# A change to a kernel

A Trainium2 kernel in raw Bass. Each change is traced through the code before it is run; then its result is given, and at the end why.

## The inputs

From the reference program:

~~~python
kernel_name = 'mk_macaron_d2_jaxref_r8_0cad33'
~~~

The reference program's inputs, by name, type and shape:

~~~text
L0_attn_x: float32 [4, 256, 512]
L0_attn_wq: float32 [512, 512]
L0_attn_wk: float32 [512, 128]
L0_attn_wv: float32 [512, 128]
L0_attn_wo: float32 [512, 512]
L0_ffn_gate_w: float32 [8, 512]
L0_ffn_base_w: float32 [512, 512]
L0_ffn_base_b: float32 [512]
L0_ffn_lora_A: float32 [8, 16, 512]
L0_ffn_lora_B: float32 [8, 512, 16]
L1_attn_in_proj_w: float32 [18560, 512]
L1_attn_conv_w: float32 [10240, 1, 4]
L1_attn_conv_b: float32 [10240]
L1_attn_dt_bias: float32 [128]
L1_attn_D: float32 [128]
L1_attn_norm_w: float32 [8192]
L1_attn_out_proj_w: float32 [512, 8192]
L1_ffn_W_gate: float32 [1376, 512]
L1_ffn_W_up: float32 [1376, 512]
L1_ffn_W_down: float32 [512, 1376]
~~~

## The kernel

This version passes the check below. Parts that the changes do not touch are left out, as marked.

~~~python
from contextlib import ExitStack
import numpy as np
import concourse.bass as bass
from concourse import mybir
ALU = mybir.AluOpType
ACT = mybir.ActivationFunctionType
F32 = mybir.dt.float32
F32R = mybir.dt.float32r
BF16 = mybir.dt.bfloat16
AX = mybir.AxisListType
P = 128
B, S, D = 4, 256, 512
KC = D // P
# ... lines 14 to 18 left out
NH, NKV, HD = 32, 8, 16
# ... lines 20 to 22 left out
MH, MP, NG, NST = 128, 64, 8, 128
INTER = MH * MP
TPG = INTER // NG // P
# ... lines 26 to 35 left out
def build(nc, x_in, w0_in, b0_in, lb_in, wqkv_in, wo_in, fa_in, fb_in, ma_in, mb_in, dtw_in, chp_in, cst_in, out):
# ... lines 37 to 48 left out
    xTh = place("xTh", [P, KC, NT * P], F32R)
    xTl = place("xTl", [P, KC, NT * P], F32R)
# ... lines 51 to 65 left out
    wqh = place("wqh", [P, KC, NQKV], F32R, slotA_at)
    wql = place("wql", [P, KC, NQKV], F32R, slotA_at + KC * NQKV * 4)
    woh = place("woh", [P, KC, D], F32R, slotB_at)
    wol = place("wol", [P, KC, D], F32R, slotB_at + KC * D * 4)
    oT_at = top[0]
    worh = place("wo_raw", [P, KC, D], F32)
# ... lines 72 to 74 left out
    w0h = place("w0h", [P, KC, W0], F32R)
    w0l = place("w0l", [P, KC, W0], F32R)
# ... lines 77 to 92 left out
    w0raw = place("w0raw", [P, KC, W0], F32, kT_at)
# ... lines 94 to 128 left out
    wqraw = place("wqraw", [P, KC, NQKV], F32, wq_at)
# ... lines 130 to 146 left out
    ctok = place("ctok", [P, NT, MH], F32)
# ... lines 148 to 163 left out
    eb = place("eb", [P, 2, 2, NT + B, P], F32)
# ... lines 165 to 181 left out
    def sem(name):
        return ctx.enter_context(nc.semaphore(name))
    x_in_s = [sem(f"x_loaded{t}") for t in range(NT)]
    cst_in_s = sem("constants_loaded")
    chp_s = sem("params_loaded")
    w0_s = [sem(f"w0_loaded{kc}") for kc in range(KC)]
    lb_s, wq_s, wo_s, b0_s = (sem(n) for n in ("lb_loaded", "wqkv_loaded", "wo_loaded", "b0_loaded"))
    wres_hi, wres_lo = sem("resident_hi"), sem("resident_lo")
    w0_hi, w0_lo = sem("w0_hi"), sem("w0_lo")
    const_b = sem("bf16_constants")
    pads = sem("pads_cleared")
    x_new = sem("x_tile_updated")
    ln_var, ln_rstd, ln_norm, ln_tp, ln_hi, ln_lo = (
        sem(n) for n in ("ln_variance", "ln_rstd", "ln_normalized", "ln_transposed", "ln_hi", "ln_lo"))
    dve_step = sem("dve_step")
    act_step = sem("act_step")
    l0_bias, l0_mm, l0_max, l0_exp, l0_lw = (sem(n) for n in ("l0_bias", "l0_products", "l0_max", "l0_exp", "l0_lw"))
    l0_lwt, l0_lwhi, l0_lwlo, l0_lora = (sem(n) for n in ("l0_lw_transposed", "l0_lw_hi", "l0_lw_lo", "l0_lora"))
    a_proj, a_v, a_rope, a_qkt, a_qt, a_kt = (
        sem(n) for n in ("a_projected", "a_v_ready", "a_rope_ready", "a_qk_transposed", "a_qT_ready", "a_kT_ready"))
    a_qh, a_ql, a_kh, a_kl, a_pt2, a_tr2 = (
        sem(n) for n in ("a_q_hi", "a_q_lo", "a_k_hi", "a_k_lo", "a_probsT_second_ready", "a_second_transposed"))
    a_s, a_nm, a_exp, a_rc, a_p, a_tr, a_pt, a_pv, a_ohi, a_olo, a_o = (
        sem(n) for n in ("a_scores", "a_negmax", "a_exp", "a_recip", "a_probs", "a_probs_transposed", "a_probsT_ready",
                         "a_pv", "a_out_hi", "a_out_lo", "a_out_projected"))
    rawA_s = [sem(f"rawA_loaded{i}") for i in range(SLOTA)]
    rawB_s = [sem(f"rawB_loaded{i}") for i in range(SLOTB)]
    A_hi, A_lo, B_hi, B_lo = (sem(n) for n in ("wA_hi", "wA_lo", "wB_hi", "wB_lo"))
    f_gu, f_g, f_h, f_hh, f_hl = (
        sem(n) for n in ("f_gate_up", "f_silu", "f_hidden", "f_hidden_hi", "f_hidden_lo"))
    m_dtp, m_dts, m_dtd, m_dtt, m_dA, m_cst, m_csf, m_end, m_u, m_wdt, m_erow, m_ctt, m_ctok, m_scr = (
        sem(n) for n in ("m_dt_product", "m_dt_act", "m_dt_ready", "m_dt_transposed", "m_dA", "m_cumsum", "m_cs_ready",
                         "m_to_chunk_end", "m_chunk_end_decay", "m_end_weights", "m_start_decay", "m_cs_transposed",
                         "m_cs_tokens", "m_scratch_written"))
    m_dttok = sem("m_dt_tokens")
    m_in, m_acc, m_tap, m_conv, m_gate = (
        sem(n) for n in ("m_in_product", "m_conv_start", "m_conv_taps", "m_conv_silu", "m_gate_silu"))
    m_cb, m_cbm, m_exp, m_s, m_tr, m_xdt = (
        sem(n) for n in ("m_cb_product", "m_cb_masked", "m_exp", "m_s", "m_x_transposed", "m_xdt"))
    m_rows = [sem(f"m_rows_loaded{i}") for i in range(2)]
    m_y, m_yx, m_yg, m_yhi, m_ylo, m_sq, m_ss, m_out, m_osum = (
        sem(n) for n in ("m_y", "m_y_skip", "m_y_gated", "m_y_hi", "m_y_lo", "m_sq", "m_sumsq", "m_out_product",
                         "m_out_summed"))
    m_sqt = sem("m_square")
    m_lsq = sem("m_last_square")
    m_second = sem("m_second_ends_loaded")
# ... lines 228 to 233 stand in the diff
    m_par = sem("m_params")
    out_s = sem("out_stored")
    XB = [0, 0, 8, 16, 24, 24 + NT * NG]
    A0M = 2 * 2 * NF
    A0G = A0M + 1
    NA_G = 2 + 2 * TPG
    A0F = A0G + NG * NA_G
    B0G = 2 * NF
    B0F = B0G + NG * TPG
# ... lines 243 to 299 left out
    def _(sp):
# ... lines 301 to 303 left out
        for kc in range(KC):
# ... lines 305 to 312 left out
        def load_A(n, src, g=0, per=0):
            slot, m = n % SLOTA, n - SLOTA
            if g == 0 and A0G <= m < A0G + 4:
                sp.wait_ge(m_in, chunk_count(0, 2 * (m - A0G) + 1))
            elif A0G <= m and n < A0F + SLOTA:
                sp.wait_ge(m_in, g * (2 * per) + 2 * (m - A0G) + 2)
            elif m == A0M:
                sp.wait_ge(m_dtp, 2)
            elif m >= 0:
                sp.wait_ge(f_gu, m + 1 if m < A0M else 4 * NF + m - A0F + 1)
            sp.dma_start(rawA[:, slot, :], src).then_inc(rawA_s[slot], 16)
        def load_B(n, src, g=0, per=0):
# ... lines 325 to 327 left out
            elif m >= B0G or per:
                sp.wait_ge(m_out, g * (NT * per // 2) + OB + NT * ((m - B0G) // 2 + 1))
            elif m >= 0:
                sp.wait_ge(m_out, m + 1)
            sp.dma_start(rawB[:, slot, :], src).then_inc(rawB_s[slot], 16)
        def swiglu_loads(a0, b0, first):
            if first:
# ... lines 335 to 338 left out
            for h in range(2):
                for f in range(NF):
                    for u in range(2):
                        n = (h * NF + f) * 2 + u
                        if first or n >= 4:
                            load_A(a0 + n, fa_in[f, u])
                    load_B(b0 + h * NF + f, fb_in[f])
        def mamba_A(i, g):
            src = ma_in[g * NA_G + i] if isinstance(g, int) else ma_in[bass.ds(g * NA_G + i, 1)].squeeze(0)
            load_A(A0G + i, src, g, NA_G)
# ... lines 349 to 351 left out
        def mamba_rows(v, g):
# ... lines 353 to 356 left out
            sp.dma_start(eb[:, v % 2, :, :, :], scr[h].partition_broadcast(P)).then_inc(m_rows[v % 2], 16)
        def step(v, g, last=False):
# ... lines 359 to 370 left out
        def first_rows(p):
# ... lines 372 to 375 left out
            sp.dma_start(eb[:, 0, :, rows, :], scr[0:2, rows, :].partition_broadcast(P)).then_inc(m_first[p], 16)
            for h in range(2):
                sp.dma_start(eb[:, 0, h, NT + 2 * p:NT + 2 * p + 2, :],
                             scr[h, last, :].partition_broadcast(P)).then_inc(m_first[p], 16)
# ... lines 380 to 384 left out
        sp.dma_start(eb[:, 1, :, 0:NT, :], scr[2:4, 0:NT, :].partition_broadcast(P)).then_inc(m_rows[1], 16)
        for h in range(2):
            sp.dma_start(eb[:, 1, h, NT:NT + B, :],
# ... lines 388 to 406 left out
    def _(pool):
# ... lines 408 to 413 left out
        def split_lo(k, lo, raw, hi):
            pool.wait_ge(wres_hi, k + 1)
            nc.gpsimd.tensor_tensor(lo, raw, hi.bitcast(F32), ALU.subtract).then_inc(wres_lo, 1)
# ... lines 417 to 419 left out
        pool.wait_ge(w0_lo, KC)
# ... lines 421 to 441 left out
        def key_lo(b, j):
# ... lines 443 to 451 left out
            nc.gpsimd.tensor_tensor(kk[rows, 1, :, j, :], kT[rows, :, b * S:(b + 1) * S],
                                    kk[rows, 0, :, j, :].bitcast(F32), ALU.subtract).then_inc(a_kl, 1)
        for t in range(NT):
# ... lines 455 to 460 left out
            nc.gpsimd.tensor_tensor(qk[:, t % 2, 0:NH, HD:2 * HD].bitcast(F32R), qs[:, t % 2, :, :],
                                    qk[:, t % 2, 0:NH, 0:HD], ALU.subtract).then_inc(a_ql, 1)
# ... lines 463 to 472 left out
        for n in range(16 * B):
# ... lines 474 to 478 left out
            elif b + 1 < B and 4 <= s < 8:
# ... lines 480 to 485 left out
        def lo_A(n, g=0, per=0):
            pool.wait_ge(A_hi, g * per + n + 1)
            slot = n % SLOTA
            nc.gpsimd.tensor_tensor(wAl[:, slot, :], rawA[:, slot, :], wAh[:, slot, :].bitcast(F32),
                                    ALU.subtract).then_inc(A_lo, 1)
        def lo_B(n, g=0, per=0):
            pool.wait_ge(B_hi, g * per + n + 1)
            slot = n % SLOTB
            nc.gpsimd.tensor_tensor(wBl[:, slot, :], rawB[:, slot, :], wBh[:, slot, :].bitcast(F32),
                                    ALU.subtract).then_inc(B_lo, 1)
# ... lines 496 to 522 left out
        def square(v, g, p):
            pool.wait_ge(m_yg, 2 * (g * TPG + v) + p + 1 + FREE)
            half = slice(512 * p, 512 * p + 512)
            y = gt[:, v % 2, half]
            if v == 0:
                pool.wait_ge(m_ss, g + FREE)
                nc.gpsimd.tensor_tensor(sq[:, half], y, y, ALU.mult).then_inc(m_sq, 1)
            else:
                k = g * 2 * (TPG - 1) + 2 * (v - 1) + p + 1
                pool.wait_ge(m_sq, 2 * (g * TPG + v) + p + FREE)
# ... lines 533 to 538 stand in the diff
                                    ALU.pow).then_inc(m_rstd, 1)
        def step(v, g, last=False, first=False):
            for i in step_tiles(v, last):
                lo_A(A0G + i, g, NA_G)
            if last and v == TPG - 2:
                for u in range(4):
                    lo_A(A0F + u)
            if v % 2 == 1:
                lo_B(B0G + v + 1, g, TPG)
                lo_B(B0G + v + 2, g, TPG)
            if v == 0 and not first:
# ... lines 550 to 553 left out
            square(v, g, 1)
        def last_rstd(p):
            pool.wait_ge(m_var, NG + p + FREE)
            tiles = slice(4 * p, 4 * p + 4)
            nc.gpsimd.tensor_tensor(rstd[:, tiles], ss[:, tiles], cst[:, C_POW:C_POW + 4],
                                    ALU.pow).then_inc(m_rstd, 1)
        def finish():
            last_rstd(0)
            for t in range(AHEAD):
# ... lines 563 to 569 stand in the diff
        step(0, 0, first=True)
        step(1, 0)
        for g in range(NG - 1):
            for v in range(2, TPG):
                step(v, g)
            step(0, g + 1)
            step(1, g + 1)
        for v in range(2, TPG - 1):
            step(v, NG - 1, last=True)
# ... lines 579 to 581 left out
    def _(act):
        def layer_hi(k, t, bank):
            act.wait_ge(ln_tp, 8 * k + t + 1)
            nc.scalar.activation(xTh[:, :, t * P:(t + 1) * P], ps[:, bank, :].rearrange("p (k t) -> p k t", k=KC),
                                 ACT.Copy).then_inc(ln_hi, 1)
        def normalise(k, t):
# ... lines 588 to 591 left out
            nc.scalar.activation(work[:, a, :], x[:, t, :], ACT.Identity, bias=bsh[:, a:a + 1],
                                 scale=brs[:, a:a + 1]).then_inc(ln_norm, 1)
# ... lines 594 to 603 left out
        layer_hi(0, 0, 1)
# ... lines 605 to 609 left out
        def hi_A(n, g=0, per=0):
            act.wait_ge(rawA_s[n % SLOTA], g * (16 * per // SLOTA) + after_slot_fill(n, SLOTA))
            nc.scalar.activation(wAh[:, n % SLOTA, :], rawA[:, n % SLOTA, :], ACT.Copy).then_inc(A_hi, 1)
# ... lines 613 to 627 left out
        def experts(i, k):
            def head_hi(t):
                layer_hi(*ln_tile(k, t), head_bank(*ln_tile(k, t)))
# ... lines 631 to 636 left out
            def gate_exp(t):
                act.wait_ge(l0_max, 8 * i + t + 1)
                nc.scalar.activation(e2[:, t % 2, :], v8[:, t % 2, 0:1], ACT.Exp, bias=v8[:, t % 2, 1:2],
                                     scale=-1.0).then_inc(l0_exp, 1)
            for t in range(NT):
# ... lines 642 to 656 left out
                if i == 1 and 1 <= t <= 4:
                    hi_A(t - 1)
# ... lines 659 to 681 left out
        def queries(t):
            act.wait_ge(a_qkt, t + 1)
            for m in range(2):
                nc.scalar.activation((xTh, xTl)[m][:, :, t * P:(t + 1) * P],
# ... lines 686 to 688 left out
        for t in range(1, NT):
            if AHEAD <= t + 1 < NT:
                layer_hi(1, t + 1, 0)
            values(t)
            if t == 1:
                layer_hi(1, 3, 0)
# ... lines 695 to 698 left out
        def exps(n, h):
# ... lines 700 to 703 left out
            for i, j in enumerate(heads):
                last = nc.scalar.activation(
                    probs(n)[:, 0:wide // P, j, :],
                    ps[:, score_bank(m), i * wide:(i + 1) * wide].rearrange("p (c k) -> p c k", k=P), ACT.Exp,
# ... lines 708 to 710 left out
        for n in range(N + LAG + 2):
# ... lines 712 to 720 left out
            elif n == N + 3:
                normalise(2, 1)
            elif n == N + 4:
                layer_hi(2, 0, head_bank(2, 0))
# ... lines 725 to 732 left out
            if n < 16 * B:
# ... lines 734 to 736 left out
                elif n == 3:
# ... lines 738 to 749 left out
        def swiglu(i, k, a0, b0):
            steps = ln_steps(i, k)
            for s in range(2 * NF):
                n = 2 * NF * i + s
                if s + 2 < 2 * NF or i == 0:
                    hi_A(a0 + 2 * (s + 2))
                    hi_A(a0 + 2 * (s + 2) + 1)
# ... lines 757 to 762 left out
                if s in steps:
                    layer_hi(*steps[s], 2 - 2 * (n % 2))
# ... lines 765 to 779 left out
        def fetch_starts(to, g, n):
            heads = slice(2 * TPG * g, 2 * TPG * g + n) if isinstance(g, int) else bass.ds(g * (2 * TPG), n)
            nc.scalar.activation(to[:, :, :], ctok[:, :, heads], ACT.Copy).then_inc(m_par, 1)
# ... lines 783 to 785 left out
        def conv_start(g, c, slot):
            n = conv_index(g, c)
            act.wait_ge(m_in, chunk_count(g, c))
            if n >= 6:
                act.wait_ge(m_conv, n - 1)
            elif n == 5:
                act.wait_ge(ln_tp, 40)
            nc.scalar.activation(conv_acc(g, c), ps[:, chunk_bank(g, c), :], ACT.Identity,
                                 bias=param(slot, c // 2, 4),
                                 scale=param(slot, c // 2, 3)).then_inc(m_acc, 1)
# ... lines 796 to 808 left out
        def gate_silu(g, c):
            v = (c // 2 - 2) // 2
            act.wait_ge(m_in, chunk_count(g, c))
            if not (isinstance(g, int) and g * TPG + v < 2):
                act.wait_ge(m_ylo, 2 * (g * TPG + v - 1) + FREE)
                act.wait_ge(m_sq, 2 * (g * TPG + v - 1) + FREE)
            nc.scalar.activation(gt[:, v % 2, 512 * (c % 2):512 * (c % 2) + 512], ps[:, chunk_bank(g, c), :],
                                 ACT.Silu).then_inc(m_gate, 1)
        def spans(v, g, p):
# ... lines 818 to 835 stand in the diff
            act.wait_ge(m_out, g * (NT * TPG // 2) + OB + NT * (v // 2) - 4 + 4 * p)
            half = slice(512 * p, 512 * p + 512)
            nc.scalar.activation(yTh[:, v % 2, half], gt[:, v % 2, half], ACT.Copy,
                                 scale=param(0, 2 + 2 * v, 6)).then_inc(m_yhi, 1)
        def step(v, g, last=False, first=False):
            gn, todo = step_chunks(v, g, last)
            conv = [c for c in todo if c < 4 or (c // 2) % 2 == 0]
            gate = [c for c in todo if c not in conv]
            slot = 0
# ... lines 845 to 847 left out
            for i in tiles[:len(tiles) // 2]:
                hi_A(A0G + i, g, NA_G)
            ending = last and v == TPG - 2
            if ending:
                hi_A(A0F)
                hi_A(A0F + 1)
            if v == 0:
                fetch_params(0, g)
                fetch_starts(gc0, g, 2 * TPG)
                act.wait_ge(m_par, 6 * (g + 1) + 3)
            elif v == TPG - 1:
                slot = 1
                fetch_params(1, g + 1)
# ... lines 861 to 868 stand in the diff
            if ending:
                hi_A(A0F + 2)
                hi_A(A0F + 3)
            if len(conv) > 2:
                conv_silu(gn, conv[0])
                conv_start(gn, conv[2], slot)
                conv_silu(gn, conv[1])
                conv_start(gn, conv[3], slot)
                y_hi(g, v, 0)
                y_hi(g, v, 1)
                conv_silu(gn, conv[2])
                conv_start(gn, conv[4], slot)
                conv_silu(gn, conv[3])
                conv_start(gn, conv[5], slot)
                spans(*vn, 1)
                conv_silu(gn, conv[4])
                conv_silu(gn, conv[5])
            else:
                spans(*vn, 1)
                conv_silu(gn, conv[0])
                conv_silu(gn, conv[1])
                if ending:
                    decay_exp(*vn, 0)
                    decay_exp(*vn, 1)
                y_hi(g, v, 0)
            gate_silu(gn, gate[0])
# ... lines 895 to 901 stand in the diff
                decay_exp(*vn, 1)
            if v % 2 == 1:
                hi_B(B0G + v + 1, g, TPG)
                hi_B(B0G + v + 2, g, TPG)
        def finish():
            for p in range(2):
                y_hi(NG - 1, TPG - 1, p)
                nc.scalar.activation(xdt[:, 4 * p:4 * p + 4, :].rearrange("p t q -> p (t q)"),
                                     gt[:, (TPG - 1) % 2, 512 * p:512 * p + 512], ACT.Square).then_inc(m_lsq, 1)
            hi_B(B0F)
            normalise(5, 0)
            for t in range(1, AHEAD):
                normalise(5, t)
                layer_hi(5, t - 1, YBANK[(t - 1) % 2])
            layer_hi(5, AHEAD - 1, YBANK[(AHEAD - 1) % 2])
        def dt_act(p, i):
            cols = slice(512 * p, 512 * p + 512)
            if i == 0:
                act.wait_ge(m_dtp, p + 1)
                nc.scalar.activation(dts[:, 0, cols], ps[:, (3, 6)[p], :], ACT.Identity,
                                     bias=chp[:, CP_DT:CP_DT + 1]).then_inc(m_dts, 1)
                return
            act.wait_ge(m_dts, 4 * p + i)
            if i == 1:
                nc.scalar.activation(dts[:, 1, cols], dts[:, 0, cols], ACT.Abs).then_inc(m_dts, 1)
            elif i == 2:
                nc.scalar.activation(dts[:, 2, cols], dts[:, 1, cols], ACT.Exp, scale=-1.0).then_inc(m_dts, 1)
            else:
                nc.scalar.activation(dts[:, 1, cols], dts[:, 2, cols], ACT.Ln, bias=1.0).then_inc(m_dts, 1)
        def dt_tokens(p):
            act.wait_ge(m_dtt, p + 1)
            nc.scalar.activation(dtt[:, 4 * p:4 * p + 4, :], ps[:, (7, 6)[p], :].rearrange("p (t h) -> p t h", t=4),
                                 ACT.Copy).then_inc(m_dttok, 1)
        def running_sums(p):
            act.wait_ge(m_cst, p + 1)
            nc.scalar.activation(csf[:, 4 * p:4 * p + 4, :], ps[:, 4, :].rearrange("p (t l) -> p t l", t=4),
                                 ACT.Copy).then_inc(m_csf, 1)
        def token_sums(p):
            act.wait_ge(m_ctt, p + 1)
            nc.scalar.activation(ctok[:, 4 * p:4 * p + 4, :], ps[:, 7, :].rearrange("p (t h) -> p t h", t=4),
                                 ACT.Copy).then_inc(m_ctok, 1)
        def end_sums(p):
            act.wait_ge(m_end, p + 1)
            nc.scalar.activation(wdt[:, 2 * p:2 * p + 2, :],
                                 ps[:, YBANK[p], 0:2 * P].rearrange("p (b h) -> p b h", b=2),
                                 ACT.Copy).then_inc(m_ends, 1)
        def end_decays():
            act.wait_ge(m_ends, 2)
            nc.scalar.activation(wdt[:, :, :], wdt[:, :, :], ACT.Exp).then_inc(m_u, 1)
        def second_exp():
            act.wait_ge(m_second, 32)
# ... lines 953 to 958 stand in the diff
        fetch_params(1, 0)
        act.wait_ge(m_par, 2)
        conv_start(0, 0, 1)
        hi_A(A0M + 4)
        hi_A(A0M + 5)
        layer_hi(4, 4, 4)
# ... lines 965 to 992 stand in the diff
        end_sums(0)
        end_sums(1)
        conv_silu(0, 4)
# ... lines 996 to 1007 stand in the diff
        act.sem_inc(m_yhi, FREE)
        step(0, 0, first=True)
        step(1, 0, first=True)
        for g in range(NG - 1):
            for v in range(2, TPG):
                step(v, g)
            step(0, g + 1)
            step(1, g + 1)
        for v in range(2, TPG - 1):
# ... lines 1017 to 1020 left out
    def _(dve):
# ... lines 1022 to 1035 left out
        def layer_norm(k, t):
# ... lines 1037 to 1040 left out
            nc.vector.tensor_scalar(work[:, s, :], x[:, t, :], bmv[:, s, 0:1], brs[:, s:s + 1],
                                    ALU.subtract, ALU.mult).then_inc(ln_norm, 1)
# ... lines 1043 to 1049 left out
        def layer_lo(k, t, bank):
            dve.wait_ge(ln_hi, 8 * k + t + 1)
            cols = slice(t * P, (t + 1) * P)
            nc.vector.tensor_tensor(xTl[:, :, cols], ps[:, bank, :].rearrange("p (k t) -> p k t", k=KC),
                                    xTh[:, :, cols].bitcast(F32), ALU.subtract).then_inc(ln_lo, 1)
        def layer(k, first, end, bank, update=None):
            for t in range(first, end + 2):
# ... lines 1057 to 1060 left out
                if first <= t - 1 < NT:
                    layer_norm(k, t - 1)
                if t - 2 >= first:
# ... lines 1064 to 1071 left out
        def experts(i, k):
            def w0_rest(kc):
                dve.wait_ge(w0_hi, kc + 1)
                nc.vector.tensor_tensor(w0l[:, kc, :], w0raw[:, kc, :], w0h[:, kc, :].bitcast(F32),
                                        ALU.subtract).then_inc(w0_lo, 1)
# ... lines 1077 to 1095 left out
            def weighted_lo(m):
                n = 8 * i + m
                dve.wait_ge(l0_lwhi, n + 1)
                nc.vector.tensor_tensor(lwTl[:, n % 2, :], ps[:, 0, 0:P], lwTh[:, n % 2, :].bitcast(F32),
                                        ALU.subtract).then_inc(l0_lwlo, 1)
# ... lines 1101 to 1200 left out
        def attention():
# ... lines 1202 to 1232 left out
            for n in range(N + LAG + 4):
# ... lines 1234 to 1252 left out
                if n >= LAG + 2 and (n - LAG - 2) % 4 == 3:
# ... lines 1254 to 1256 left out
                    nc.vector.tensor_tensor(oTl[:, at:at + 2, :], ps[:, 1, 0:256].rearrange("p (k t) -> p k t", k=2),
                                            oTh[:, at:at + 2, :].bitcast(F32), ALU.subtract).then_inc(a_olo, 1)
# ... lines 1259 to 1263 left out
                elif n == N + 1:
                    statistics(2, 1)
                elif n == N + 2:
                    shift(2, 0)
                    shift(2, 1)
                elif n == N + 3:
                    statistics(2, 2)
                elif n == N + LAG + 3:
# ... lines 1272 to 1274 left out
        def swiglu(i, k):
# ... lines 1276 to 1281 left out
            for s in range(2 * NF):
# ... lines 1283 to 1295 left out
                nc.vector.tensor_tensor(hl[:, n % 2, :], hs[:, n % 2, :], hh[:, n % 2, :].bitcast(F32),
                                        ALU.subtract).then_inc(f_hl, 1)
# ... lines 1298 to 1324 left out
        def taps(g, c, which=(1, 2, 3)):
            n = conv_index(g, c)
            acc = conv_acc(g, c).rearrange("p (b l) -> p b l", b=2)
            src = ps[:, chunk_bank(g, c), :].rearrange("p (b l) -> p b l", b=2)
            for j in which:
                if j == 1:
                    dve.wait_ge(m_acc, n + 1)
                else:
                    dve.wait_ge(m_tap, 3 * n + j - 1)
                nc.vector.scalar_tensor_tensor(out=acc[:, :, j:S], in0=src[:, :, 0:S - j],
                                               scalar=param(g, c // 2, 3 - j), in1=acc[:, :, j:S],
                                               op0=ALU.mult, op1=ALU.add).then_inc(m_tap, 1)
# ... lines 1337 to 1352 left out
        def decay_off(v, g, p):
            k = g * TPG + v
            if k == 0:
                dve.wait_ge(m_first[p], 48)
                dve.wait_ge(m_exp, p + 1)
            elif k == 1:
                dve.wait_ge(m_second, 32)
                dve.wait_ge(m_exp, 3)
            else:
                dve.wait_ge(m_rows[v % 2], 16 * (k // 2 + v % 2))
            if v == 0:
                dve.wait_ge(m_cbm, B * (g + 1))
            e = eb[:, v % 2, :, NT + 2 * p:NT + 2 * p + 2, :].rearrange("p h t q -> p h (t q)")
            w = cbO[:, 2 * p:2 * p + 2, :].rearrange("p t q -> p (t q)")
            nc.vector.tensor_tensor(e, e, w.unsqueeze(1).to_broadcast([P, 2, 2 * P]), ALU.mult)
        def decay(v, g, p):
            dve.wait_ge(m_exp, 2 * (g * TPG + v) + p + 1)
            e = eb[:, v % 2, :, 4 * p:4 * p + 4, :].rearrange("p h t q -> p h (t q)")
# ... lines 1371 to 1386 left out
        def y_lo(g, v, p):
            half = slice(512 * p, 512 * p + 512)
            dve.wait_ge(m_yhi, 2 * (g * TPG + v) + p + 1 + FREE)
            nc.vector.scalar_tensor_tensor(out=yTl[:, v % 2, half], in0=gt[:, v % 2, half],
                                           scalar=param(g, 2 + 2 * v, 6), in1=yTh[:, v % 2, half].bitcast(F32),
                                           op0=ALU.mult, op1=ALU.subtract).then_inc(m_ylo, 1)
# ... lines 1393 to 1457 left out
        def step(v, g, last=False, first=False):
            gn, todo = step_chunks(v, g, last)
            conv = [c for c in todo if c < 4 or (c // 2) % 2 == 0]
            drain = v % 2 == 0 and not first
            before = (v - 1, g) if v else (TPG - 1, g - 1)
            taps(gn, conv[0])
            taps(gn, conv[1], (1,))
            if drain:
                evacuate(*before, 4)
            taps(gn, conv[1], (2, 3))
# ... lines 1468 to 1485 left out
            if len(conv) > 2:
                taps(gn, conv[2])
# ... lines 1488 to 1491 left out
            if len(conv) > 2:
                taps(gn, conv[3])
# ... lines 1494 to 1497 left out
            if len(conv) > 2:
                taps(gn, conv[4])
                taps(gn, conv[5])
                for b in range(B):
                    mask_cb(gn, b)
            vn = next_step(v, g)
            late_off = (first and v == 0) or (v == 1 and g > 0)
            if not ending and not late_off:
                decay_off(*vn, 0)
                decay_off(*vn, 1)
            if not ending:
                scale_x(*vn, 0)
            if v % 2 == 1:
                evacuate(v, g, 0)
            if not ending:
                scale_x(*vn, 1)
# ... lines 1514 to 1516 left out
            if not ending and late_off:
                decay_off(*vn, 0)
                decay_off(*vn, 1)
            if not ending:
                decay(*vn, 0)
                decay(*vn, 1)
# ... lines 1523 to 1525 left out
        def dt_clip(p):
            cols = slice(512 * p, 512 * p + 512)
            dve.wait_ge(m_dts, 4 * p + 4)
            link(nc.vector.scalar_tensor_tensor(out=dts[:, 0, cols], in0=dts[:, 0, cols], scalar=0.0,
                                                in1=dts[:, 1, cols], op0=ALU.max, op1=ALU.add))
            nc.vector.tensor_scalar(dts[:, 0, cols], dts[:, 0, cols], 0.001, 100.0, ALU.max,
# ... lines 1532 to 1543 left out
        taps(0, 0)
# ... lines 1545 to 1550 left out
        add_down(6)
        layer_norm(4, 5)
        layer_stats(4, 6)
        layer_lo(4, 4, 4)
        add_down(7)
        layer_norm(4, 6)
        layer_stats(4, 7)
        layer_lo(4, 5, 5)
        layer_norm(4, 7)
# ... lines 1560 to 1571 stand in the diff
            mask_cb(0, b)
        dve.sem_inc(m_yg, FREE)
        dve.sem_inc(m_ylo, FREE)
        dve.sem_inc(m_yx, FREE)
        dve.sem_inc(m_osum, FREE)
        end_weights(0)
        end_weights(1)
        dve.wait_ge(m_wdt, 2)
        scale_x(0, 0, 0)
# ... lines 1581 to 1585 left out
        step(0, 0, first=True)
# ... lines 1587 to 1589 left out
            for v in range(3, TPG):
                step(v, g)
            for v in range(3):
                step(v, g + 1)
        for v in range(3, TPG - 1):
            step(v, NG - 1, last=True)
        finish()
        swiglu(1, 5)
    @block.tensor
# ... lines 1599 to 1607 stand in the diff
            pe.wait_ge(ln_norm, 8 * k + t + 1)
            need = 8 * k + t + (0 if single else -1)
            if need >= 1:
                pe.wait_ge(ln_lo, need)
            for kc in range(KC):
                last = nc.tensor.transpose(ps[:, bank, kc * P:(kc + 1) * P], work[:, t % 2, kc * P:(kc + 1) * P], ident)
            last.then_inc(ln_tp, 1)
        def xT(t):
            cols = slice(t * P, (t + 1) * P)
            return [xTh[:, kc, cols] for kc in range(KC)], [xTl[:, kc, cols] for kc in range(KC)]
        def experts(i, k):
# ... lines 1619 to 1636 left out
            def head(t):
# ... lines 1638 to 1641 left out
                layer_transpose(kn, tn, bank, bank == 1)
# ... lines 1643 to 1646 left out
            passes = [(a, w, kc) for a, w in terms for kc in range(KC)]
# ... lines 1648 to 1650 left out
            for t in range(-1 if i == 0 else 1, NT - i):
# ... lines 1652 to 1658 left out
                elif t < 3:
# ... lines 1660 to 1662 left out
                for n, (a, w, kc) in enumerate(passes):
                    if early and n < KC:
                        pe.wait_ge(w0_hi, kc + 1)
                    elif early and n < 2 * KC:
                        pe.wait_ge(w0_lo, kc + 1)
                    elif early and n == 2 * KC:
# ... lines 1669 to 1704 left out
        def project_half(t, m):
# ... lines 1706 to 1709 left out
            last = product(ps[:, proj_bank(t, m), 0:384], xh, xl, [wqh[:, kc, w] for kc in range(KC)],
                           [wql[:, kc, w] for kc in range(KC)])
# ... lines 1712 to 1718 left out
        def first_expert_tile(k):
            pe.wait_ge(ln_lo, 8 * k + 1)
            xh, xl = xT(0)
            for half in range(2):
                w = slice(half * HALF0, (half + 1) * HALF0)
                last = product(ps[:, (2, 5)[half], 0:HALF0], xh, xl, [w0h[:, kc, w] for kc in range(KC)],
                               [w0l[:, kc, w] for kc in range(KC)])
# ... lines 1726 to 1728 left out
        def attention():
# ... lines 1730 to 1742 left out
            def scores(n, h):
# ... lines 1744 to 1749 left out
                q = (xTh, xTl)[tt][:, r, t * P:(t + 1) * P]
# ... lines 1751 to 1766 left out
            for t in range(NT):
                if AHEAD <= t + 1 < NT:
                    layer_transpose(1, t + 1, 0, True)
# ... lines 1770 to 1774 left out
                if t == 1:
                    layer_transpose(1, 3, 0, True)
# ... lines 1777 to 1780 left out
            for n in range(N + LAG + 3):
                if n < N:
# ... lines 1783 to 1789 left out
                    elif n == 2:
# ... lines 1791 to 1798 left out
                if n >= LAG + 1 and (n - LAG - 1) % 4 == 3 and n - LAG - 1 < N:
# ... lines 1800 to 1807 left out
                    for q, (kc, par) in enumerate(terms):
                        for j in range(4):
                            cols = slice(HD, 3 * HD) if par == 0 else slice(0, 2 * HD)
                            last = mm(ps[32 * j:32 * j + 32, 1, 0:256], vv[:, 2 * b + kc, 4 * tt + j, cols],
# ... lines 1812 to 1826 left out
                if n == N + 3:
                    pe.wait_ge(a_exp, UNITS * B)
                    layer_transpose(2, 0, head_bank(2, 0), True)
                elif n == N + 5:
                    layer_transpose(2, 1, head_bank(2, 1), False)
# ... lines 1832 to 1846 left out
        def wA(n):
            s = n % SLOTA
            v = [w[:, s, :].rearrange("p (k c) -> p k c", k=KC) for w in (wAh, wAl)]
            return [v[0][:, kc, :] for kc in range(KC)], [v[1][:, kc, :] for kc in range(KC)]
        def first_pair(i, k, a0):
            for part in range(2):
                pe.wait_ge(ln_lo, 8 * k + 2 + 2 * part)
                cols = slice(256 * part, 256 * part + 256)
                for u in range(2):
# ... lines 1856 to 1859 left out
                    last = product(ps[:, u, cols], wh, wl, [xTh[:, kc, cols] for kc in range(KC)],
                                   [xTl[:, kc, cols] for kc in range(KC)])
                    if part == 1:
                        last.then_inc(f_gu, 1)
                    elif i == 0:
                        pe.wait_ge(x_new, XB[k] + 6)
                        layer_transpose(k, 2 + u, head_bank(k, 2 + u), False)
                    elif u == 0:
                        layer_transpose(k, 3, YBANK[1], False)
        def swiglu(i, k, a0, b0):
            steps = ln_steps(i, k)
            for s in range(2 * NF + 1):
                n = 2 * NF * i + s
                if s < 2 * NF:
# ... lines 1874 to 1889 left out
                    for u in range(2):
# ... lines 1891 to 1893 left out
                        cols = slice(512 * half, 512 * half + 512)
                        last = product(ps[:, 2 * (n % 2) + u, :], wh, wl, [xTh[:, kc, cols] for kc in range(KC)],
                                       [xTl[:, kc, cols] for kc in range(KC)])
                        last.then_inc(f_gu, 1)
                if s in steps:
                    pe.wait_ge(f_g, n)
                    layer_transpose(*steps[s], 2 - 2 * (n % 2), True)
                if s == 2 * NF and i == 0:
                    chunk(0, 0)
                if s >= 1:
                    m = s - 1
                    nb = b0 + m
                    if m % NF == 0 and (m > 0):
                        pe.wait_ge(x_new, XB[k] + 8 + 4)
                    pe.wait_ge(f_hl, n)
                    pe.wait_ge(B_lo, nb + 1)
                    slot = (n - 1) % 2
                    for q in range(4):
                        cols = slice(q * P, (q + 1) * P)
                        last = product(ps[:, 4 + q, :], [hh[:, slot, cols]], [hl[:, slot, cols]],
# ... lines 1914 to 1920 stand in the diff
            if g == 0 and c < 8:
                bank = chunk_bank(g, c)
                if c == 0:
                    pe.wait_ge(f_h, 2 * NF - 1)
                elif c == 2:
                    pe.wait_ge(f_g, 2 * NF)
                elif c == 6:
                    pe.wait_ge(m_dts, 1)
                elif c % 2:
                    pe.wait_ge(ln_lo, 40)
                    pe.wait_ge(m_tap, 3 * {1: 0, 3: 1, 5: 2, 7: 3}[c] + 3)
            else:
                p = c - 3
                gp = g if p >= 0 else g - 1
                p = p % GCH
                ptile = p // 2
                if ptile < 2 or ptile % 2 == 0:
                    k = p if ptile < 2 else 4 + (ptile - 2) // 2 * 2 + p % 2
                    pe.wait_ge(m_tap, 3 * (gp * XCH + k) + 3)
                else:
                    pe.wait_ge(m_gate, gp * 2 * TPG + (ptile - 3) // 2 * 2 + p % 2 + 1 + (g == 0 and c == 9))
# ... lines 1942 to 1950 stand in the diff
                pe.wait_ge(m_cbm, B * g + b - 1)
            else:
                pe.wait_ge(m_conv, XCH * g + 4)
                if not (isinstance(g, int) and g == 0):
                    pe.wait_ge(m_osum, 32 * g - 8 + FREE)
            o = b * S
            mm(ps[:, bank, 0:256], bT[:, o:o + P], cT[:, o:o + S], True, True)
            mm(ps[:, bank, 256:384], bT[:, o + P:o + S], cT[:, o + P:o + S], True, True).then_inc(m_cb, 1)
        def transposes(v, g, p):
# ... lines 1960 to 1963 left out
            for t in range(4):
                cols = slice((4 * p + t) * P, (4 * p + t + 1) * P)
                last = nc.tensor.transpose(ps[:, TBANK[p], t * P:(t + 1) * P], xc[:, v % 2, cols], ident)
            last.then_inc(m_tr, 1)
        def y_products(v, g, p):
# ... lines 1969 to 1973 left out
            for q in range(2):
                b = 2 * p + q
                first, second = slice(q * S, q * S + P), slice(q * S + P, q * S + S)
                for h, rows in halves:
                    mm(ps[rows, YBANK[p], first], xdt[:, 2 * b, rows], eb[:, v % 2, h, 2 * b, :], True, True,
                       tile_position=(0, MP * h))
                for h, rows in halves:
                    mm(ps[rows, YBANK[p], second], xdt[:, 2 * b + 1, rows], eb[:, v % 2, h, 2 * b + 1, :], True, False,
                       tile_position=(0, MP * h))
                for h, rows in halves:
                    last = mm(ps[rows, YBANK[p], second], xo[:, b, rows], eb[:, v % 2, h, NT + b, :], False, True,
                              tile_position=(0, MP * h))
            last.then_inc(m_y, 1)
        def out_products(v, g, half):
# ... lines 1988 to 1992 left out
            for t in range(4 * half, 4 * half + 4):
                if t == 0:
                    pe.wait_ge(m_osum, 32 * g + 8 * j - 1 + FREE)
                elif t in (1, 2):
# ... lines 1997 to 2003 left out
                cols = slice(t * P, (t + 1) * P)
                last = product(ps[:, OBANK[t % 3], :], [yTh[:, q, cols] for q in range(2)],
                               [yTl[:, q, cols] for q in range(2)], [wBh[:, q, :] for q in nb],
# ... lines 2007 to 2014 left out
        def step(v, g, last=False, first=False):
            gn, todo = step_chunks(v, g, last)
            chunk(gn, todo[0])
            chunk(gn, todo[1])
            if v % 2 == 0 and not first:
# ... lines 2020 to 2026 left out
            if ending:
                chunk(gn, todo[2])
                transposes(v + 1, g, 0)
                transposes(v + 1, g, 1)
                chunk(gn, todo[3])
                return
            for c in todo[2:7]:
                chunk(gn, c)
            if v == TPG - 1:
                bc(gn, 0)
                bc(gn, 1)
                chunk(gn, todo[7])
# ... lines 2039 to 2044 left out
        def last_out(t, vs):
            cols = slice(t * P, (t + 1) * P)
            nb = [(B0G + v) % SLOTB for v in vs]
            return product(ps[:, FBANK[t], :], [yTh[:, v % 2, cols] for v in vs], [yTl[:, v % 2, cols] for v in vs],
# ... lines 2049 to 2061 left out
        def finish():
# ... lines 2063 to 2083 left out
            layer_transpose(5, 0, YBANK[0], False)
# ... lines 2085 to 2087 left out
            layer_transpose(5, 1, YBANK[1], False)
# ... lines 2089 to 2091 left out
            layer_transpose(5, 2, YBANK[0], False)
        def dt_product(p):
            wh, wl = wA(A0M)
            cols = slice(512 * p, 512 * p + 512)
            product(ps[:, (3, 6)[p], :], wh, wl, [xTh[:, kc, cols] for kc in range(KC)],
                    [xTl[:, kc, cols] for kc in range(KC)]).then_inc(m_dtp, 1)
        def dt_transpose(p):
            pe.wait_ge(m_dtd, p + 1)
            for t in range(4):
                cols = slice((4 * p + t) * P, (4 * p + t + 1) * P)
                last = nc.tensor.transpose(ps[:, (7, 6)[p], t * P:(t + 1) * P], dts[:, 0, cols], ident)
            last.then_inc(m_dtt, 1)
        def sums(p):
            pe.wait_ge(m_dA, p + 1)
            if p:
                pe.wait_ge(m_csf, 1)
            for t in range(4):
                last = mm(ps[:, 4, t * P:(t + 1) * P], dA[:, 4 * p + t, :], tri, True, True)
            last.then_inc(m_cst, 1)
            if p:
                pe.wait_ge(m_dttok, 2)
            mm(ps[:, YBANK[p], 0:2 * P].rearrange("p (b h) -> p b h", b=2), low, dA[:, 4 * p:4 * p + 4:2, :],
               True, True).then_inc(m_end, 1)
        def sums_transpose(p):
            pe.wait_ge(m_csf, p + 1)
            if p:
                pe.wait_ge(m_ctok, 1)
            else:
                pe.wait_ge(m_dttok, 1)
            for t in range(4):
                last = nc.tensor.transpose(ps[:, 7, t * P:(t + 1) * P], csf[:, 4 * p + t, :], ident)
            last.then_inc(m_ctt, 1)
        swiglu(0, 3, 0, 0)
        pe.wait_ge(f_h, 2 * NF)
        dt_product(0)
        chunk(0, 2)
# ... lines 2128 to 2148 stand in the diff
        for b in range(B):
            bc(0, b)
        pe.sem_inc(m_y, FREE)
        pe.sem_inc(m_ss, FREE)
        pe.wait_ge(m_ends, 2)
        transposes(0, 0, 0)
        transposes(0, 0, 1)
        step(0, 0, first=True)
        for g in range(NG - 1):
# ... lines 2158 to 2186 left out
def kernel(**inputs):
# ... lines 2188 to 2204 left out
    wo = a["L0_attn_wo"].reshape(2, 4, 2, 2, HD, D).transpose(1, 3, 4, 0, 2, 5).reshape(P, KC, D)
# ... lines 2206 to 2241 left out
~~~

## The check

Each version is built for the chip and then run in the instruction-level simulator with its race detector on. The run must end, and the outputs must be finite and agree with the reference within bounds. A version can fail by a data race, a semaphore race, a deadlock, NaN or inf, wrong values, a read of memory that it has not written, or a refusal by the build. The simulator fills memory that was never written with NaN and refuses most reads of bytes that still belong to an earlier tile. The race detector takes semaphore waits and drains, with what follows from them, as order. Queue order serves between TensorE's matmuls and transposes, except in the row-tile case below; on another engine it does not order a compute instruction's write after an earlier compute instruction's read, whatever the distance. It also counts as data races, when nothing orders them, two engines on one PSUM bank and 32-partition quadrant, reads included; two matmuls from different row tiles of one tiling mode into one bank and quadrant; and two Pool instructions in which different Q7 cores both read or both write the same 16 partitions, the cores being counted from each operand's start partition. A wait on an engine's compute instruction covers its earlier compute instructions. Most reads of SBUF or PSUM bytes last written under another tensor's name are refused, padding included.

## Change 1, to the kernel above

~~~diff
--- before.py
+++ after.py
@@ -228,6 +228,7 @@
     m_ends = sem("m_end_sums")
     m_first = [sem(f"m_first_rows_loaded{i}") for i in range(2)]
     m_neg = sem("m_decay_exponent")
+    m_neg_first = sem("m_first_decay_exponent")
     m_rstd = sem("m_rstd")
     m_var = sem("m_mean_square")
     ln_shift = sem("ln_shift")
@@ -533,6 +534,17 @@
                 nc.gpsimd.tensor_tensor(sqt[:, :], y, y, ALU.mult).then_inc(m_sqt, 1)
                 pool.wait_ge(m_sqt, k)
                 nc.gpsimd.tensor_tensor(sq[:, half], sq[:, half], sqt[:, :], ALU.add).then_inc(m_sq, 1)
+        def first_spans(v, p):
+            if v == 0:
+                pool.wait_ge(m_first[p], 48)
+            else:
+                pool.wait_ge(m_rows[1], 16)
+            pool.wait_ge(m_ctok, p + 1)
+            for h in (0,) if p else range(2):
+                for t in range(4 * p, 4 * p + 4):
+                    e = eb[:, v, h, t, :]
+                    last = nc.gpsimd.tensor_scalar(e, e, ctok[:, t, 2 * v + h:2 * v + h + 1], 0.0, ALU.subtract, ALU.min)
+            last.then_inc(m_neg_first, 1)
         def rstd_of(g):
             pool.wait_ge(m_var, g + 1 + FREE)
             nc.gpsimd.tensor_tensor(rstd[:, :], ss[:, :], cst[:, C_POW:C_POW + NT],
@@ -563,7 +575,10 @@
                 layer_rstd(5, t)
             last_rstd(1)
             lo_B(B0F)
+        first_spans(0, 0)
+        first_spans(0, 1)
         lo_A(A0G + 5)
+        first_spans(1, 0)
         pool.sem_inc(m_sq, FREE)
         pool.sem_inc(m_var, FREE)
         pool.sem_inc(m_rstd, FREE)
@@ -818,18 +833,29 @@
             k = g * TPG + v
             if k == 0:
                 act.wait_ge(m_first[p], 48)
+                act.wait_ge(m_ctok, p + 1)
             else:
                 act.wait_ge(m_rows[v % 2], 16 * (k // 2 + v % 2))
-            for h in range(2):
+            for h in (1,) if k == 0 else range(2):
                 for t in range(4 * p, 4 * p + 4):
                     start = ctok[:, t, h:h + 1] if k == 0 else gc1[:, t, h:h + 1] if v == 0 else gc0[:, t, 2 * v + h:2 * v + h + 1]
                     last = nc.scalar.activation(eb[:, v % 2, h, t, :], eb[:, v % 2, h, t, :], ACT.Relu, bias=start,
                                                 scale=-1.0)
             last.then_inc(m_neg, 1)
         def decay_exp(v, g, p):
-            act.wait_ge(m_neg, 2 * (g * TPG + v) + p + 1)
+            k = g * TPG + v
             e = eb[:, v % 2, :, 4 * p:4 * p + 4, :].rearrange("p h t q -> p h (t q)")
-            nc.scalar.activation(e, e, ACT.Exp, scale=-1.0).then_inc(m_exp, 1)
+            if k == 0 and p == 1:
+                act.wait_ge(m_neg_first, 2)
+                nc.scalar.activation(e[:, 0, :], e[:, 0, :], ACT.Exp)
+                act.wait_ge(m_neg, 1)
+                nc.scalar.activation(e[:, 1, :], e[:, 1, :], ACT.Exp, scale=-1.0).then_inc(m_exp, 1)
+            elif k < 2 and p == 0:
+                act.wait_ge(m_neg_first, 2 * k + 1)
+                nc.scalar.activation(e, e, ACT.Exp).then_inc(m_exp, 1)
+            else:
+                act.wait_ge(m_neg, max(2, 2 * k + p - 1))
+                nc.scalar.activation(e, e, ACT.Exp, scale=-1.0).then_inc(m_exp, 1)
         def y_hi(g, v, p):
             k = g * TPG + v
             act.wait_ge(m_yg, 2 * k + p + 1 + FREE)
@@ -861,8 +887,10 @@
                 fetch_starts(gc1, g + 1, 2)
                 act.wait_ge(m_par, 6 * (g + 1) + 6)
             vn = next_step(v, g)
+            opening = first and v == 0
             conv_start(gn, conv[0], slot)
-            spans(*vn, 0)
+            if not opening:
+                spans(*vn, 0)
             conv_start(gn, conv[1], slot)
             for i in tiles[len(tiles) // 2:]:
                 hi_A(A0G + i, g, NA_G)
@@ -895,7 +923,7 @@
             if len(conv) == 2:
                 y_hi(g, v, 1)
             gate_silu(gn, gate[1])
-            if first and v == 0:
+            if opening:
                 second_exp()
             if not ending:
                 decay_exp(*vn, 0)
@@ -953,6 +981,7 @@
             e = eb[:, 1, :, NT:NT + B, :].rearrange("p h t q -> p h (t q)")
             nc.scalar.activation(e, e, ACT.Exp)
         def first_exp(p):
+            act.wait_ge(m_first[p], 48)
             e = eb[:, 0, :, NT + 2 * p:NT + 2 * p + 2, :].rearrange("p h t q -> p h (t q)")
             nc.scalar.activation(e, e, ACT.Exp)
             decay_exp(0, 0, p)
@@ -965,28 +994,28 @@
         dt_act(0, 0)
         dt_act(0, 1)
         layer_hi(4, 5, 5)
+        layer_hi(4, 6, 4)
+        conv_start(0, 2, 1)
+        layer_hi(4, 7, 5)
         dt_act(0, 2)
-        conv_start(0, 2, 1)
-        layer_hi(4, 6, 4)
-        layer_hi(4, 7, 5)
         dt_act(0, 3)
+        dt_act(1, 0)
+        dt_act(1, 1)
         conv_start(0, 4, 1)
+        dt_tokens(0)
+        dt_act(1, 2)
+        dt_act(1, 3)
+        running_sums(0)
+        conv_start(0, 1, 1)
         hi_B(B0G)
         hi_B(B0G + 1)
-        dt_tokens(0)
-        dt_act(1, 0)
-        dt_act(1, 1)
-        dt_act(1, 2)
-        running_sums(0)
-        dt_act(1, 3)
-        conv_start(0, 1, 1)
         conv_start(0, 3, 1)
+        token_sums(0)
         dt_tokens(1)
-        token_sums(0)
         conv_silu(0, 0)
+        running_sums(1)
         conv_silu(0, 2)
         conv_start(0, 5, 1)
-        running_sums(1)
         conv_silu(0, 1)
         conv_silu(0, 3)
         gate_silu(0, 6)
@@ -996,12 +1025,11 @@
         conv_silu(0, 5)
         token_sums(1)
         gate_silu(0, 7)
-        spans(0, 0, 0)
         end_decays()
         first_exp(0)
+        hi_A(A0G + 5)
         spans(0, 0, 1)
         first_exp(1)
-        hi_A(A0G + 5)
         act.wait_ge(m_csf, 2)
         nc.scalar.activation(erow[:, :, :], csf[:, 1:NT:2, :], ACT.Exp).then_inc(m_erow, 1)
         act.sem_inc(m_par, 4)
@@ -1560,12 +1588,15 @@
         layer_lo(4, 6, 4)
         layer_lo(4, 7, 5)
         dt_clip(0)
-        taps(0, 2)
+        taps(0, 2, (1,))
         decay_rate(0)
-        taps(0, 4)
+        taps(0, 2, (2, 3))
+        taps(0, 4, (1, 2))
         dt_clip(1)
-        taps(0, 1)
+        taps(0, 4, (3,))
+        taps(0, 1, (1, 2))
         decay_rate(1)
+        taps(0, 1, (3,))
         taps(0, 3)
         taps(0, 5)
         for b in range(B):
@@ -1599,9 +1630,11 @@
     def _(pe):
         def mm(o, l, r, start, end, **kw):
             return nc.tensor.matmul(o, l, r, start=start, stop=end, **kw)
-        def product(o, lh, ll, rh, rl, start=True, end=True, **kw):
+        def product(o, lh, ll, rh, rl, start=True, end=True, between={}, **kw):
             passes = [(a, b) for l, r in ((lh, rh), (lh, rl), (ll, rh)) for a, b in zip(l, r)]
             for n, (a, b) in enumerate(passes):
+                if n in between:
+                    between[n]()
                 last = mm(o, a, b, start and n == 0, end and n == len(passes) - 1, **kw)
             return last
         def layer_transpose(k, t, bank, single):
@@ -1914,7 +1947,7 @@
                                        [wBh[:, nb % SLOTB, :]], [wBl[:, nb % SLOTB, :]],
                                        m % NF == 0, m % NF == NF - 1)
                     last.then_inc(m_out, 1)
-        def in_chunk(g, c):
+        def in_chunk(g, c, between={}):
             tile, half = c // 2, c % 2
             n = A0G + tile
             pe.wait_ge(A_lo, g * NA_G + n + 1)
@@ -1942,9 +1975,9 @@
             wh, wl = wA(n)
             cols = slice(512 * half, 512 * half + 512)
             return product(ps[:, chunk_bank(g, c), :], wh, wl, [xTh[:, kc, cols] for kc in range(KC)],
-                           [xTl[:, kc, cols] for kc in range(KC)])
-        def chunk(g, c):
-            in_chunk(g, c).then_inc(m_in, 1)
+                           [xTl[:, kc, cols] for kc in range(KC)], between=between)
+        def chunk(g, c, between={}):
+            in_chunk(g, c, between).then_inc(m_in, 1)
         def bc(g, b):
             bank = CBANK[b % 2]
             if b >= 2:
@@ -2128,21 +2161,17 @@
         layer_transpose(4, 4, 4, False)
         chunk(0, 4)
         layer_transpose(4, 5, 5, False)
-        chunk(0, 6)
-        layer_transpose(4, 6, 4, False)
-        layer_transpose(4, 7, 5, False)
+        chunk(0, 6, {2: lambda: layer_transpose(4, 6, 4, False), 8: lambda: layer_transpose(4, 7, 5, False)})
         pe.wait_ge(x_new, XB[4] + NT)
         pe.wait_ge(ln_lo, 40)
         dt_product(1)
+        chunk(0, 1)
         dt_transpose(0)
-        chunk(0, 1)
-        sums(0)
-        chunk(0, 3)
+        chunk(0, 3, {8: lambda: sums(0)})
         sums_transpose(0)
         pe.wait_ge(m_dts, 5)
         dt_transpose(1)
-        chunk(0, 5)
-        sums(1)
+        chunk(0, 5, {10: lambda: sums(1)})
         chunk(0, 7)
         sums_transpose(1)
         pe.wait_ge(m_gate, 1)
~~~

### Trace

1. Hunks, in order.
 - New semaphore `m_neg_first`.
 - Pool gains `first_spans(v, p)`: in-place `tensor_scalar` on `eb[:, v, h, t, :]` with scalar `ctok`.
 - Pool main calls it for (0,0) and (0,1), then (1,0) after `lo_A(A0G + 5)`.
 - ACT `spans` at k=0 now covers only h=1 and waits on `m_ctok`. `decay_exp` gets three branches with new `m_neg` counts.
 - ACT `step` drops `spans(*vn, 0)` at the opening. `first_exp` gains an `m_first[p]` wait.
 - ACT prologue is reordered: `layer_hi`, `dt_act`, `hi_B`, `token_sums`, `running_sums`, `hi_A(A0G + 5)`. `spans(0, 0, 0)` is removed.
 - DVE splits `taps` around `dt_clip` and `decay_rate`.
 - PE `product`, `in_chunk` and `chunk` take `between`. Transposes and `sums` run inside chunks 6, 3 and 5, and `chunk(0, 1)` goes ahead of `dt_transpose(0)`.

2. Arithmetic. Old: `Relu(-e + start)`, then `Exp` with scale -1, which is exp(-max(start-e,0)) = exp(min(e-start,0)). New Pool path: `ALU.subtract, ALU.min` with 0.0, then plain `Exp`. The values are the same.
 For v=1, `ctok[:, t, 2 * v + h]` is head 2 or 3. `fetch_starts(gc0, 0, ...)` copies heads 0..2*TPG of the same `ctok`, so the start value is the same.
 Coverage at k=0, p=1: Pool does h=0 with `for h in (0,) if p`, and ACT does h=1. `decay_exp` applies no scale to `e[:, 0, :]` and scale -1.0 to `e[:, 1, :]`. The halves match.

3. Do the `m_neg` counts still match? Increments: `spans(0,0,1)` gives 1, `spans(1,0,1)` gives 2 (the opening skips p=0), `spans(2,0,0)` gives 3, `spans(2,0,1)` gives 4.
 Waits: (0,1) asks 1. (1,0,1) asks max(2, 2+1-1)=2. (2,0,0) asks 3. (2,0,1) asks 4. At k=63, p=1 the wait is 126, and the total of increments is 128-2=126.
 `m_neg_first` gets 1, 2 and 3 in Pool order, with waits of 1 (k=0, p=0), 2 (k=0, p=1) and 3 (k=1, p=0). `max` needs integers, and the ACT loop is a plain `for g in range(NG - 1)`. `m_exp` still rises once per call, so DVE's `2 * (g * TPG + v) + p + 1` holds.

4. Are Pool's new reads ordered after their writers? `first_spans(0,p)` waits for `m_first[p]` 48, which is 16 + 2×16 in `first_rows`, and for `m_ctok` p+1, which covers tiles 4p..4p+3. `first_spans(1,0)` waits for `m_rows[1]` 16, the count that `spans` at k=1 asked for.
 While Pool reads `ctok` tiles 0..3, `token_sums(1)` writes tiles 4..7, which are other bytes. Pool's h=0 and ACT's h=1 writes are also disjoint.
 Every operand starts at partition 0, so each Q7 core keeps its own 16 partitions. All operands are fp32 SBUF, so the Trainium skill's ban on GpSimd touching PSUM does not bite. The argument order is that of the DVE `tensor_scalar` in `layer_norm`.

5. Waits lost with `spans(0, 0, 0)` and the opening `spans(*vn, 0)`: `m_first[0]` and `m_rows[1]`. `first_exp` now waits for `m_first[p]` itself before its exponent of the `NT + 2 * p` rows. `m_rows[1]` reaches ACT through `m_neg_first` 3, and `spans(1,0,1)` waits for it directly.
 ACT's later `ctok` reads in `fetch_starts` follow `act.wait_ge(m_ctok, p + 1)` with p=1.

6. PE inside chunk 6. Chunk 6 waits for `m_dts` 1, so it takes dt bank 3 after `dt_act(0, 0)` has read it. Transposes of tiles 6 and 7 go to banks 4 and 5. Could a transpose disturb the open accumulation? The skill's `has_written` clearing is per bank, and these banks differ.
 `layer_transpose(4, 6, 4, False)` waits for `ln_norm` 39 and `ln_lo` 37; tile 7 waits for 40 and 38. The `ln_lo` counts come from DVE's printed `layer_lo(4, 4, 4)` and `layer_lo(4, 5, 5)`, which need `layer_hi` of tiles 4 and 5, both earlier on ACT. Chunk 6 reads only columns 0..511, so it does not need tiles 6 and 7.
 `m_in` rides on the last product matmul, so the order 0,2,4,6,1,3,5,7 is kept.

7. ACT's `layer_hi(4, 6, 4)` now precedes `conv_start(0, 2)`. Does anything leading to transpose 6 need that conv? Chunk 4 has no tap wait, and printed DVE code reaches `taps(0, 2, (1,))` only after `layer_lo(4,7,5)`. No cycle forms.

8. Following the rest of the prologue across engines:
 - PE `dt_product(1)` needs `ln_lo` 40. `chunk(0, 1)` needs `m_tap` 3, from `taps(0, 0)`, long done.
 - `dt_act(1,0)` needs `m_dtp` 2 and adds the fifth `m_dts`; `dt_act(1,1)` waits for 5. `dt_clip(0)` waits for 4, `dt_clip(1)` for 8.
 - `dt_transpose(0)` feeds `dt_tokens(0)`, behind only `conv_start(0, 4)`, whose chunk is done. DVE then passes `decay_rate(0)` (waits not printed; its natural input is `m_dttok` 1) and finishes `taps(0, 2, (2, 3))`.
 - Chunk 3 needs `m_tap` 6, then met. `sums(0)` needs `m_dA` 1, produced before those taps. `running_sums(0)` waits for it and nothing in chunk 3 needs a later ACT instruction.
 - `sums_transpose(0)` needs `m_csf` 1 and `m_dttok` 1, then `token_sums(0)` runs. `dt_transpose(1)` needs `m_dtd` 2, from `dt_clip(1)` after `taps(0, 4, (1, 2))`.
 - Chunk 5 needs `m_tap` 9, from `taps(0, 4, (3,))`. `sums(1)` needs `m_dA` 2, `m_csf` 1 and `m_dttok` 2; `dt_tokens(1)` precedes `running_sums(1)` on ACT. `conv_start(0, 1)` is also earlier, so `taps(0, 1, (1, 2))` proceeds.
 - Chunk 7 needs `m_tap` 12, after the split `taps(0, 1, (3,))`.
 Tap numbering is by n, and the splits keep the order 0,2,4,1.

9. Do `sums(0)` and `sums(1)` share a bank with chunk 3 or 5? They write bank 4 and `YBANK[p]`. Bank 4 is free after `ln_lo` 40, and the second pass waits for `m_csf` 1. `YBANK`'s definition is not printed; `end_sums` reads it long after chunks 3 and 5 are written in the earlier order, so an equal bank would already have lost `YBANK[0]`, and the `m_dttok` 2 wait fits bank 6 for p=1.

10. Moved `hi_B(B0G)`. Pool's `lo_B` line is not printed. In the earlier ACT order `layer_hi(4, 7, 5)` came before `hi_B`, and it needed chunk 6's `A_lo` and the layer-4 statistics, so Pool cannot have these behind `lo_B`. The later `hi_B` delays without closing a cycle.

11. Pool against ACT: `lo_A(A0G + 5)` sits behind `first_spans(0,1)`, which needs `m_first[1]` and `m_ctok` 2. `token_sums(1)` comes before `first_exp(0)` on ACT. `first_exp(0)` needs only `m_neg_first` 1, then `hi_A(A0G + 5)` runs before `first_exp(1)`. SP's omitted lines cannot be checked fully, but the earlier ACT code met both `m_first` waits before `hi_A(A0G + 5)`.

12. No fault found. The riskiest new access is Pool's in-place write of `eb` beside ACT's exponent, closed by `act.wait_ge(m_neg_first, 2 * k + 1)` and `act.wait_ge(m_neg_first, 2)`. The residual doubt lies in omitted SP and DVE lines. The forecast is a pass.

Verdict before the run: it passes the check (chance of passing: 86 in 100).

### Result

The version passed the check. It also gave the right result on a Trainium2 chip.

## Why change 1 passed

A near version failed with a data race:

~~~text
RaceCondition: Single-core race (core 0)
READ(ctok_110) without proper synchronization with prior op WRITE(ctok_110) which is Activation instruction #609, but this READ is only synchronized with Activation instructions through #606.
Prior Instruction I-4080 : ACT Activation wait:S[m_cs_transposed]>=2 out=[dt.float32@ctok_110_set+512:[[1024, 128], [1, 512]]] in=[dt.float32@ps_set+3584:[[4096, 128], [1, 512]], 0, 1, 0] func=ActivationFunctionType.Copy  update:S[m_cs_tokens]++1
[cut]
~~~

From that version to this one:

~~~diff
--- before.py
+++ after.py
@@ -834,4 +834,5 @@
             if k == 0:
                 act.wait_ge(m_first[p], 48)
+                act.wait_ge(m_ctok, p + 1)
             else:
                 act.wait_ge(m_rows[v % 2], 16 * (k // 2 + v % 2))
~~~

The weak place is the Activation engine reading its own `ctok`. `spans(0, 0, 1)` takes `ctok[:, t, h:h + 1]` as bias for tiles 4 to 7, which `token_sums(1)` writes shortly before on the same engine.

In the kernel before the change, `spans(0, 0, 0)` followed `token_sums(1)`, and `first_exp(0)` then waited for `m_neg` 1. A wait on an engine's compute instruction covers its earlier compute instructions (the check's rule), so that wait covered `token_sums(1)`. The change removes `spans(0, 0, 0)`, and `first_exp(0)` waits for `m_neg_first` 1 instead. Pool posts that after `m_ctok` 1, which vouches for `token_sums(0)` only.

The added `act.wait_ge(m_ctok, p + 1)`, 2 at p=1, restores the order. Without it the near version raced: the message names Activation #609 as writer, waiting for `S[m_cs_transposed]>=2` and writing from element 512, which is tile 4, so it is `token_sums(1)`. The read is ordered only through #606. The printed part of the message names no reader, but the differing line guards only the bias reads of `spans(0, 0, 1)`, the one call with `k == 0`.

The deciding rule comes from the check: waits and drains give order, and between one engine's compute instructions queue order serves only for TensorE's matmuls and transposes, except in the row-tile case. The near version on a chip: not run. The Trainium skill's VectorE page reports a stale per-partition operand when the same engine wrote it in the op just before, including a ScalarE accumulator output used as `scale`; here other Activation instructions come between.

The trace in hindsight. The forecast was right, but the trace did not test the main risk. No step asked what orders the `ctok` read in `spans(0, 0, 1)` after `token_sums(1)`; step 5 quoted the deciding wait only for `fetch_starts`.

Step 5 is incomplete in "Waits lost ... `m_first[0]` and `m_rows[1]`": the `m_neg` 1 wait, which covered `token_sums(1)`, went too. Step 8 is false in "behind only `conv_start(0, 4)`": `dt_act(1, 0)` and `dt_act(1, 1)` also come between `dt_act(0, 3)` and `dt_tokens(0)`. Step 11 is false in "needs only `m_neg_first` 1": `first_exp(0)` also waits for `m_first[0]` 48, which Pool awaits too before it posts that count. Step 12 is false in naming the `eb` access riskiest; the near run points to `ctok`.

Step 3's counts hold, 126 included. Steps 8 to 11 leaned partly on left-out lines: `decay_rate`, `YBANK`, Pool's `lo_B`, SP's loads. The pass settles those doubts for this check.

To carry over. When work moves to another engine and a consumer's wait moves to that engine's semaphore, list which earlier writes the old wait also covered, those of the consumer's own engine included. Then find a new wait for each later read of them.
